# A change to a kernel

A Trainium2 kernel in Tile for eight cores. Each change is traced through the code before it is run; then its result is given, and at the end why.

## The inputs

From the reference program:

~~~python
kernel_name = 'mk_macaron_d1_jaxref_r8_542a7a'
_drawn_inputs = setup_float32
def setup_float32(seed: int=0):
    np.random.seed(seed)
    _w = jnp.asarray
    def _L0_attn_setup():
        import jax, jax.numpy as jnp
        import numpy as np
        B, L, D, H = (4, 128, 128, 16)
        HD = D // H
        MAX_LEN = 128
        SCALE = HD ** 0.5
        def _rel_idx(seq_len):
            r = jnp.arange(seq_len)
            dist = r[None, :] - r[:, None]
            return jnp.clip(dist, -MAX_LEN, MAX_LEN) + MAX_LEN
        key = jax.random.key(0)
        ks = jax.random.split(key, 7)
        sd = 1.0 / np.sqrt(D)
        x = jax.random.normal(ks[0], (B, L, D), dtype=jnp.float32)
        Wq = jax.random.normal(ks[1], (D, D), dtype=jnp.float32) * sd
        Wk = jax.random.normal(ks[2], (D, D), dtype=jnp.float32) * sd
        Wv = jax.random.normal(ks[3], (D, D), dtype=jnp.float32) * sd
        Wo = jax.random.normal(ks[4], (D, D), dtype=jnp.float32) * sd
        pek = jax.random.normal(ks[5], (2 * MAX_LEN + 1, HD), dtype=jnp.float32) / np.sqrt(HD)
        pev = jax.random.normal(ks[6], (2 * MAX_LEN + 1, HD), dtype=jnp.float32) / np.sqrt(HD)
        return {'x': x, 'Wq': Wq, 'Wk': Wk, 'Wv': Wv, 'Wo': Wo, 'pek': pek, 'pev': pev}
    _L0_attn_in = _L0_attn_setup()
    def _L0_ffn_setup():
        import jax, jax.numpy as jnp
        import numpy as np
        B, S, D = (4, 512, 128)
        DD = 4 * D
        N_EXPERTS = 8
        CAPACITY = 1.0
        LN_EPS = 1e-05
        key = jax.random.key(0)
        ks = jax.random.split(key, 8)
        s1 = 1.0 / np.sqrt(D)
        s2 = 1.0 / np.sqrt(DD)
        return {'x': jax.random.normal(ks[0], (B, S, D), jnp.float32), 'gate_w': jax.random.normal(ks[1], (N_EXPERTS, D), jnp.float32) * 0.02, 'ln_w': jnp.ones((D,), jnp.float32), 'ln_b': jnp.zeros((D,), jnp.float32), 'fc1s': jax.random.normal(ks[2], (N_EXPERTS, DD, D), jnp.float32) * s1, 'b1s': jax.random.normal(ks[3], (N_EXPERTS, DD), jnp.float32) * s1, 'fc2s': jax.random.normal(ks[4], (N_EXPERTS, D, DD), jnp.float32) * s2, 'b2s': jax.random.normal(ks[5], (N_EXPERTS, D), jnp.float32) * s2}
    _L0_ffn_in = _L0_ffn_setup()
    _d = {'L0_attn_x': _L0_attn_in['x'], 'L0_attn_Wq': _L0_attn_in['Wq'], 'L0_attn_Wk': _L0_attn_in['Wk'], 'L0_attn_Wv': _L0_attn_in['Wv'], 'L0_attn_Wo': _L0_attn_in['Wo'], 'L0_attn_pek': _L0_attn_in['pek'], 'L0_attn_pev': _L0_attn_in['pev'], 'L0_ffn_gate_w': _L0_ffn_in['gate_w'], 'L0_ffn_ln_w': _L0_ffn_in['ln_w'], 'L0_ffn_ln_b': _L0_ffn_in['ln_b'], 'L0_ffn_fc1s': _L0_ffn_in['fc1s'], 'L0_ffn_b1s': _L0_ffn_in['b1s'], 'L0_ffn_fc2s': _L0_ffn_in['fc2s'], 'L0_ffn_b2s': _L0_ffn_in['b2s']}
    _x0 = _d['L0_attn_x']
    _d['L0_attn_x'] = jax.random.normal(jax.random.fold_in(jax.random.key(0), 1), (16, 256, 128), dtype=_x0.dtype)
    del _x0
    return _d
def setup_float32(seed=0):
    import zlib
    import numpy as np
    out = dict(_drawn_inputs(seed))
    spreads = {'L0_ffn_ln_w': (1.0, 0.6), 'L0_ffn_ln_b': (0.0, 0.8)}
    factors = {'L0_ffn_b1s': 8.0, 'L0_ffn_b2s': 8.0}
    for name, (base, spread) in spreads.items():
        noise = np.random.default_rng([zlib.crc32(name.encode()), seed]).standard_normal(out[name].shape)
        drawn = base * np.exp(spread * noise) if base else spread * noise
        out[name] = jnp.asarray(drawn.astype(out[name].dtype))
    for name, factor in factors.items():
        out[name] = (out[name] * factor).astype(out[name].dtype)
    return out
def setup_inputs():
    return {k: jnp.asarray(v).astype(jnp.bfloat16) for k, v in setup_float32(0).items()}
~~~

## The kernel

This version passes the check below. Parts that the changes do not touch are left out, as marked.

~~~python
import numpy as np
import concourse.bass as bass
from concourse import mybir
F32 = mybir.dt.float32
F16 = mybir.dt.float16
BF = mybir.dt.bfloat16
ACT = mybir.ActivationFunctionType
ALU = mybir.AluOpType
AX = mybir.AxisListType
GROUPS = [list(range(8))]
EPS = 1e-5
ROUNDS = 6
# ... lines 13 to 23 left out
def bcast(ap, dim, n):
    return ap.unsqueeze(dim).broadcast_to(list(ap.shape[:dim]) + [n] + list(ap.shape[dim:]))
def setup(k):
    nc, tc, cst, stg, ps, ins = k.nc, k.tc, k.cst, k.stg, k.ps, k.ins
    k.x_sb = cst.tile([128, 4, 128], BF, name="x_sb")
    fc1n = stg.tile([128, 4, 128], BF, name="fc1n")
    fc2n = stg.tile([128, 512], BF, name="fc2n")
    gln = stg.tile([10, 128], BF, name="gln")
    b1n = stg.tile([8, 512], BF, name="b1n")
    b2n = stg.tile([8, 128], BF, name="b2n")
    wn = {n: stg.tile([128, 128], BF, name="n" + n) for n in ("Wq", "Wk", "Wv", "Wo")}
    ekn = stg.tile([128, 3, 2, 64], BF, name="ekn")
    k.pvn = pvn = stg.tile([128, 2048], BF, name="pvn")
# ... lines 37 to 43 left out
    nc.sync.dma_start(out=b2n[:], in_=ins["L0_ffn_b2s"][:, :])
    for n in ("Wq", "Wk", "Wv", "Wo"):
        nc.sync.dma_start(out=wn[n][:], in_=ins["L0_attn_" + n][:, :])
# ... lines 47 to 51 left out
    k.idb = cst.tile([128, 128], BF, name="idb")
    nc.gpsimd.memset(k.idb[:], 0.0)
    nc.gpsimd.affine_select(k.idb[:], k.idb[:], pattern=[[-1, 128]], compare_op=ALU.not_equal, fill=1.0, base=0, channel_multiplier=1)
    k.idf = cst.tile([128, 128], F32, name="idf")
    nc.gpsimd.memset(k.idf[:], 0.0)
    nc.gpsimd.affine_select(k.idf[:], k.idf[:], pattern=[[-1, 128]], compare_op=ALU.not_equal, fill=1.0, base=0, channel_multiplier=1)
# ... lines 58 to 63 left out
    k.hmr = stg.tile([128, 16], F32, name="hmr")
# ... lines 65 to 67 left out
    jint = stg.tile([128, 1], mybir.dt.int32, name="jint")
# ... lines 69 to 73 left out
    ones = stg.tile([128, 128], BF, name="ones")
# ... lines 75 to 77 left out
    warm = stg.tile([1, 1], F32, name="warm")
    k.warm = warm
    nc.scalar.activation(warm[:], k.ones1[0:1, 0:1], ACT.Exp)
    xTp = ps.tile([128, 4, 128], BF, name="xTp", tag="mid")
    for i in range(4):
        nc.tensor.transpose(xTp[:, i, :], k.x_sb[:, i, :], k.idb[:])
    k.xT0 = cst.tile([128, 4, 128], BF, name="xT0")
    nc.scalar.copy(k.xT0[:], xTp[:])
    w1 = stg.tile([128, 512], BF, name="w1")
    w2 = stg.tile([128, 512], BF, name="w2")
    t1 = ps.tile([128, 4, 128], BF, name="t1", tag="mid")
    for a in range(4):
        nc.tensor.transpose(t1[:, a, :], fc1n[:, a, :], k.idb[:])
    nc.scalar.copy(w1[:], t1[:].rearrange("p a f -> p (a f)"))
# ... lines 92 to 95 left out
    def gate_consts():
        tg = ps.tile([128, 10], BF, name="tg", tag="sm")
        nc.tensor.transpose(tg[:], gln[:], k.idb[0:10, 0:10])
        nc.vector.tensor_copy(k.gwB[:], tg[:, 0:8])
        nc.vector.tensor_copy(gl[:], tg[:])
        gs = ps.tile([128, 8], F32, name="gs", tag="sm")
# ... lines 102 to 104 left out
    def send1():
        cc, s1 = k.cc, k.sems.pop(0)
        i1 = cc.remote_dma_broadcast_einops(k.W1[:], w1[:], remote_sem=s1, repeat="R p f -> S p R f")
        cc.wait_inc(s1, i1, acquire=[k.W1[:]])
    k.send1 = send1
    def send2():
        t2 = ps.tile([128, 4, 128], BF, name="t2", tag="mid")
        f2 = fc2n[:].rearrange("d (p a) -> d a p", a=4)
        for a in range(4):
            nc.tensor.transpose(t2[:, a, :], f2[:, a, :], k.idb[:])
        nc.scalar.copy(w2[:], t2[:].rearrange("p a f -> p (a f)"))
        cc, s2 = k.cc, k.sems.pop(0)
        i2 = cc.remote_dma_broadcast_einops(k.W2[:], w2[:], remote_sem=s2, repeat="R p f -> S p R f")
        cc.wait_inc(s2, i2, acquire=[k.W2[:]])
    k.send2 = send2
    def tables():
# ... lines 121 to 123 left out
        jf = stg.tile([128, 1], F32, name="jf")
        nc.vector.tensor_copy(jf[:], jint[:])
        k.jst = cst.tile([128, ROUNDS], F32, name="jst")
        for r in range(ROUNDS):
            nc.vector.tensor_scalar(k.jst[:, r:r + 1], jf[:], float(WAYS) ** -(r + 1), None, op0=ALU.mult)
    k.tables = tables
    def biases():
        k.b1T = cst.tile([128, 4, 8], F32, name="b1T")
        tb1 = ps.tile([128, 4, 8], BF, name="tb1", tag="mid")
        b1v = b1n[:].rearrange("e (p a) -> e a p", a=4)
        for a in range(4):
            nc.tensor.transpose(tb1[:, a, :], b1v[:, a, :], k.idb[0:8, 0:8])
        nc.vector.tensor_copy(k.b1T[:], tb1[:])
    k.biases = biases
    def tps(dst, src, rows, cols, tag="sm"):
# ... lines 139 to 162 stand in the diff
        mr = stg.tile([128, 8], F32, name="mr")
        nc.vector.tensor_reduce(mr[:], k.hmr[:].rearrange("p (c m) -> p m c", m=8), axis=AX.X, op=ALU.max)
        k.mrev = cst.tile([128, 64], F32, name="mrev")
        nc.vector.tensor_copy(k.mrev[:].rearrange("p (q r) -> p q r", r=8), bcast(mr[:], 1, 8))
        k.bm = cst.tile([128, 2], F32, name="bm")
        nc.vector.tensor_reduce(k.bm[:], hm.rearrange("p (r b s) -> p b r s", b=2, s=2), axis=AX.XY, op=ALU.max)
        rbm = stg.tile([128, 8], F32, name="rbm")
        nc.vector.tensor_reduce(rbm[:], hm.rearrange("p (c s) -> p c s", s=2), axis=AX.X, op=ALU.max)
        hs = stg.tile([128, 16], F32, name="hs")
        nc.vector.tensor_reduce(hs[:], k.idf[:].rearrange("p (c h) -> p h c", h=16), axis=AX.X, op=ALU.max)
        k.SelZ = cst.tile([128, 8, 16, 8], BF, name="SelZ")
        k.WqR = cst.tile([128, 16, 8, 8], BF, name="WqR")
        nc.gpsimd.tensor_copy(k.WqR[:], bcast(k.WqT.rearrange("p (h d) -> p h d", d=8), 2, 8))
        hsb = stg.tile([128, 16, 8], BF, name="hsb")
        nc.gpsimd.tensor_copy(hsb[:], bcast(hs[:], 2, 8))
        k.hsb, k.rbm = hsb, rbm
    k.consts_m = consts_m
    def consts_z():
        nc.gpsimd.tensor_tensor(k.SelZ[:].rearrange("p c h d -> p c (h d)"), bcast(k.hsb[:].rearrange("p h d -> p (h d)"), 1, 8), bcast(k.rbm[:], 2, 128), op=ALU.mult)
    k.consts_z = consts_z
    def consts_b(after):
        nc.vector.tensor_copy(pvn[0:1, 0:1], after)
# ... lines 185 to 196 stand in the diff
    k.consts_p = consts_p
    def consts_c():
        k.EK = cst.tile([128, 384], BF, name="EK")
        t = ps.tile([128, 3, 128], BF, name="tek", tag="sm")
        for t_ in range(3):
            nc.tensor.transpose(t[:, t_, :], ekn[:, t_].rearrange("p c d -> p (c d)"), k.idb[:])
        nc.vector.tensor_copy(k.EK[:], t[:].rearrange("p t c -> p (t c)"))
    k.consts_c = consts_c
    k.WoZ = cst.tile([128, 8, 128], BF, name="WoZ")
    def consts_d(dq=0):
        t = ps.tile([128, 4, 128], BF, name="tz", tag="sm")
        for j in range(4):
            nc.tensor.transpose(t[:, j, :], k.wor[:, 4 * dq + j].rearrange("o c h -> o (c h)"), k.idb[:])
# ... lines 210 to 212 left out
def warm(k, n, tag="big"):
    t = k.ps.tile([128, 512], F32, name="warm", tag=tag)
    for _ in range(n):
        k.nc.tensor.matmul(t[:], lhsT=k.idb[:], rhs=k.xT0[:].rearrange("p i t -> p (i t)"), start=True, stop=True, skip_group_check=True)
def stats(k, x, two):
# ... lines 218 to 227 left out
    if two:
        nc.vector.scalar_tensor_tensor(ve[:, 1], ve[:, 0], EPS, mv[:, :, 1], op0=ALU.mult, op1=ALU.add)
# ... lines 230 to 234 left out
def ffn(k, x, xs, xT, xout, first):
    nc, tc, wk, ps = k.nc, k.tc, k.wk, k.ps
    mv, rs = stats(k, xs, True)
    if not first:
        k.nc.scalar.copy(x[:], xs[:])
    if first:
        k.send1()
        k.gate_consts()
    lg = ps.tile([128, 4, 8], F32, name="lg", tag="sm")
    for i in range(4):
        nc.tensor.matmul(lg[:, i, :], lhsT=xT[:, i, :], rhs=k.gwB[:] if first else k.gwT, start=True, stop=True)
    mg = wk.tile([128, 4, 8], F32, name="mg", tag="mg")
    warm(k, 3 if first else 6)
    nc.vector.tensor_tensor(mg[:], bcast(mv[:, :, 0], 2, 8), bcast(k.gsum[:], 1, 4), op=ALU.mult)
    nc.vector.tensor_tensor(mg[:], lg[:], mg[:], op=ALU.subtract)
    mx = wk.tile([128, 4], F32, name="mx", tag="mx")
    nc.vector.tensor_reduce(mx[:], mg[:], axis=AX.X, op=ALU.max)
    ex = wk.tile([128, 4, 8], F32, name="ex", tag="ex")
    nc.vector.tensor_tensor(ex[:], mg[:], bcast(mx[:], 2, 8), op=ALU.subtract)
    if first:
        k.biases()
        k.send2()
        warm(k, 3)
        k.tables()
    ab = wk.tile([128, 3, 4], F32, name="ab", tag="ab")
    nc.vector.scalar_tensor_tensor(ab[:, 2], mv[:, :, 0], -1.0, rs[:, 1], op0=ALU.mult, op1=ALU.mult)
    yn = wk.tile([128, 4, 128], BF, name="yn", tag="yn")
    tpy = ps.tile([128, 512], BF, name="tpy", tag="mid")
    for i in range(4):
        if i % 2 == 0:
            nc.vector.tensor_scalar(yn[:, i, :], x[:, i, :], mv[:, i, 0:1], rs[:, 1, i:i + 1], op0=ALU.subtract, op1=ALU.mult)
        else:
            nc.scalar.activation(yn[:, i, :], x[:, i, :], ACT.Identity, scale=rs[:, 1, i:i + 1], bias=ab[:, 2, i:i + 1])
    for i in (0, 2, 1, 3):
# ... lines 269 to 276 stand in the diff
    sm = wk.tile([128, 4], F32, name="sm_", tag="sm_")
    nc.vector.tensor_reduce(sm[:], ex[:], axis=AX.X, op=ALU.add)
    nc.vector.reciprocal(sm[:], sm[:])
    p = wk.tile([128, 8, 4], F32, name="p", tag="p")
    nc.vector.tensor_tensor(p[:], ex[:].rearrange("p i e -> p e i"), bcast(sm[:], 1, 8), op=ALU.mult)
    sr = wk.tile([128, 512], F32, name="sr", tag="sr")
    cn = wk.tile([128, ROUNDS], F16, name="cn", tag="cn")
    n = wk.tile([128, ROUNDS], F32, name="n", tag="n")
    ljs = wk.tile([128, ROUNDS], F32, name="ljs", tag="ljs")
    w = wk.tile([128, 8, 4], F32, name="w", tag="w")
    wT = wk.tile([32, 128], BF, name="wT", tag="wT")
# ... lines 288 to 295 left out
    def count(r):
        step = float(WAYS) ** -(r + 1)
        c = ps.tile([128, 16], F32, name="c", tag="sm")
# ... lines 299 to 301 left out
        if r + 1 < ROUNDS:
            nc.vector.tensor_scalar(th[:, r + 1:r + 2], n[:, r:r + 1], step, ljs[:, r:r + 1], op0=ALU.mult, op1=ALU.add)
        nc.vector.tensor_scalar(lo[:, r + 1:r + 2], n[:, r:r + 1], step, lo[:, r:r + 1], op0=ALU.mult, op1=ALU.add)
        if r + 1 < ROUNDS:
            compare(r + 1)
        else:
            inc = cc.remote_dma_broadcast_einops(tr[:], lo[0:1, ROUNDS:ROUNDS + 1], remote_sem=st, repeat="R p c -> S p (R c)")
            cc.wait_inc(st, inc, acquire=[tr[:]])
    def weigh():
        tb = ps.tile([128, 8], F32, name="tb", tag="sm")
        nc.tensor.matmul(tb[:], lhsT=k.ones1[:], rhs=tr[:], start=True, stop=True)
        nc.vector.tensor_tensor(w[:], p[:], bcast(tb[:], 2, 4), op=ALU.is_ge)
        nc.vector.tensor_tensor(w[:], w[:], p[:], op=ALU.mult)
    def weigh_t():
        wTp = ps.tile([32, 128], F32, name="wTp", tag="sm")
        nc.tensor.transpose(wTp[:], w[:].rearrange("p e i -> p (e i)"), k.idf[:])
        nc.vector.tensor_copy(wT[:], wTp[:])
    oe = wk.tile([128, 8, 4, 128], BF, name="oe", tag="oe")
    os = wk.tile([128, 8, 4, 128], BF, name="os", tag="os")
    wb = [bcast(w[:, e, :], 2, 128) for e in range(8)]
# ... lines 322 to 338 stand in the diff
            o[e] = ps.tile([128, 4, 128], F32, name="o", tag="mid")[:]
        for j in range(2):
            a = 2 * f + j
# ... lines 342 to 348 stand in the diff
    nc.tensor.transpose(pTp[:], p[:].rearrange("p e i -> p (e i)"), k.idf[:])
    pT = wk.tile([32, 128], F32, name="pT", tag="pT")
    nc.vector.tensor_copy(pT[:], pTp[:])
    rcv, tr = k.rcv.pop(0), k.tr.pop(0)
    cc, sa, st = k.cc, k.sems.pop(0), k.sems.pop(0)
    inc = cc.remote_dma_broadcast_einops(rcv[:, :], pT[:], remote_sem=sa, rearrange="R (S a) t -> S R (a t)", sizes={"a": 4})
    cc.wait_inc(sa, inc, acquire=[rcv[:, :]])
    nc.vector.tensor_scalar(ab[:, 0], rs[:, 0], 0.5, 1.0, op0=ALU.mult, op1=ALU.add)
    nc.vector.scalar_tensor_tensor(ab[:, 1], mv[:, :, 0], -0.5, rs[:, 0], op0=ALU.mult, op1=ALU.mult)
    lo = wk.tile([128, ROUNDS + 1], F32, name="lo", tag="lo")
# ... lines 359 to 362 left out
    for i in range(4):
        nc.gpsimd.tensor_scalar(base[:, i, :], x[:, i, :], ab[:, 0, i:i + 1], ab[:, 1, i:i + 1], op0=ALU.mult, op1=ALU.add)
    if first:
        k.consts_b(pT[0:1, 0:1])
    up(1)
    warm(k, 4, "sm")
    for u in range(16):
# ... lines 370 to 372 left out
        for ev in at.get(u, ()):
            if ev == "s":
                spread()
            elif ev == "w":
                weigh()
                for e in range(5):
                    (nc.gpsimd if e < 3 else nc.vector).tensor_tensor(os[:, e], oe[:, e], wb[e], op=ALU.mult)
            elif ev == "t":
                weigh_t()
            elif isinstance(ev, str):
# ... lines 383 to 388 stand in the diff
            nc.vector.tensor_copy(oe[:, e], o[e])
        if u == 13:
            nc.vector.tensor_tensor(os[:, 6], o[6], wb[6], op=ALU.mult)
    for e in (5,):
        for i in range(4):
# ... lines 394 to 403 stand in the diff
    av = acc[:].rearrange("p (i d) -> p i d", i=4)
    for t in range(2):
        nc.vector.scalar_tensor_tensor(xout[:, 2 * t:2 * t + 2], av[:, 2 * t:2 * t + 2], 0.5, base[:, 2 * t:2 * t + 2], op0=ALU.mult, op1=ALU.add)
def attention(k, x, x2T):
    nc, wk, ps = k.nc, k.wk, k.ps
    mv, rs = stats(k, x, False)
    x1p = ps.tile([128, 4, 128], F32, name="x1p", tag="sm")
# ... lines 411 to 416 stand in the diff
    xb = wk.tile([128, 4, 128], BF, name="xb", tag="yn")
    for i in range(4):
        if i % 2 == 0:
# ... lines 420 to 433 stand in the diff
    KT = wk.tile([128, 2, 256], BF, name="KT", tag="KT")
    for f in range(2):
        nc.tensor.matmul(qp[:, f, :], lhsT=k.WqT, rhs=xh[:, f], start=True, stop=True)
    nc.scalar.copy(QT[:, 0], qp[:, 0])
    QX = wk.tile([128, 256, 2, 8], BF, name="QX", tag="QX")
    xu = xT[:].rearrange("d (b u q) -> d u q b", b=2, u=4)
    gq = {}
    def qx_mm(u):
        if u == 0:
            t = ps.tile([128, 8, 64, 2], F32, name="gq", tag="big")
            gq[u] = [t[:, 0:4], t[:, 4:8]]
        else:
            gq[u] = [ps.tile([128, 4, 64, 2], F32, name="gq", tag="mid")[:] for _ in range(2)]
        for h in range(8):
            for c in range(2):
                nc.tensor.matmul(gq[u][h // 4][64 * c:64 * c + 64, h % 4], lhsT=k.WqR[:, 8 * c + h].rearrange("p r d -> p (r d)"), rhs=xu[:, u],
                                 start=True, stop=True, skip_group_check=True, tile_position=(0, 64 * c))
    def qx(u, hh):
        dst = QX[:, 64 * u:64 * u + 64, :, 4 * hh:4 * hh + 4].rearrange("p q b h -> p h q b")
        nc.vector.tensor_tensor(dst, gq[u][hh], bcast(bcast(k.mrev[:], 1, 4), 3, 2), op=ALU.mult)
    QH = k.QH[:].rearrange("p (f h b q) -> p f h b q", f=2, h=8, b=2)
    def head(f, h, eng):
# ... lines 456 to 461 stand in the diff
    kp = ps.tile([128, 2, 256], F32, name="kp", tag="sm")
    for f in range(2):
        nc.tensor.matmul(kp[:, f, :], lhsT=k.WkT, rhs=xh[:, f], start=True, stop=True)
    qx_mm(1)
    for h in range(4):
        head(0, h, "a")
    head(0, 4, "v")
    head(0, 5, "v")
    head(0, 6, "v")
    head(0, 7, "v")
# ... lines 472 to 477 stand in the diff
        for kt in range(half + 1):
            P[half, kt] = wk.tile([128, 128, 32], BF, name="P%d%d" % (half, kt), tag="P", bufs=3)
    units = [(u, kt, t) for u in range(4) for kt in reversed(range(u // 2 + 1)) for t in range(2)]
    Ss = {}
    def scores(n):
        u, kt, t = units[n]
        q0 = 64 * u + 32 * t
        Ss[n] = S = ps.tile([128, 2, 512], F32, name="S", tag="big")
        Sc = S[:].rearrange("p c (q b h) -> p c b q h", b=2, h=8)
        for b in range(2):
            for c in range(2):
                nc.tensor.matmul(Sc[:, c, b], lhsT=KTv[64 * c:64 * c + 64, kt, b],
                                 rhs=QH[64 * c:64 * c + 64, u // 2, :, b, q0 % 128:q0 % 128 + 32].rearrange("p h q -> p q h"),
                                 start=(b == 0), stop=False, skip_group_check=True, tile_position=(64 * c, 0))
        for j in range(4):
            q = q0 + 8 * j
            w0 = 128 * kt - q + 255
            for c in range(2):
                nc.tensor.matmul(S[:, c, 128 * j:128 * j + 128], lhsT=k.EK[64 * c:64 * c + 64, w0:w0 + 128],
                                 rhs=QX[64 * c:64 * c + 64, q:q + 8].rearrange("p q b h -> p (q b h)"), start=False, stop=True,
                                 skip_group_check=True, tile_position=(64 * c, 0))
    def exps(n):
        u, kt, t = units[n]
        half = u // 2
        qh = 64 * (u % 2) + 32 * t
        Pt = P[half, kt][:, qh:qh + 32, :]
        nc.scalar.activation(Pt.rearrange("p q (b c h) -> p c (q b) h", b=2, c=2), Ss[n][:].rearrange("p c (x h) -> p c x h", h=8), ACT.Exp, scale=float(8.0 ** -0.5))
        if kt == half:
            nc.gpsimd.affine_select(Pt, Pt, pattern=[[1, 32], [0, 32]], compare_op=ALU.is_ge, fill=0.0, base=qh, channel_multiplier=-1)
    OT = wk.tile([128, 2, 256], BF, name="OT", tag="OT")
    Rl = wk.tile([128, 8, 2, 64], BF, name="Rl", tag="Rl")
    rrm = wk.tile([128, 2, 64], F32, name="rrm", tag="rrm")
    rr = wk.tile([128, 64], F32, name="rr", tag="rr")
    rh = wk.tile([128, 2, 64], BF, name="rh", tag="rh")
    R, O, rcs = {}, {}, {}
    def relv(u, a, kts=None):
        half = u // 2
        kts = range(half, -1, -1) if kts is None else kts
        if (u, a) not in R:
            R[u, a] = ps.tile([128, 8, 33], F32, name="R", tag="mid")
        for j in range(8):
            q4 = 16 * u + 8 * a + j
            q1 = q4 % 32
# ... lines 521 to 541 stand in the diff
        for kt in (range(half, -1, -1) if kts is None else kts):
            for b in bs:
                for h in range(4):
# ... lines 545 to 551 stand in the diff
                for t in range(2):
                    nc.tensor.matmul(rc[:, b, :, r], lhsT=k.SelZ[:, 2 * r + b].rearrange("p h d -> p (h d)"), rhs=rh[:, t, 32 * half:32 * half + 32],
# ... lines 554 to 559 stand in the diff
        for t in range(4):
            nc.tensor.matmul(vp[:, t, :], lhsT=xT[:, 128 * t:128 * t + 128], rhs=k.WvT, start=True, stop=True)
        vv = vp[:].rearrange("p t (g h d) -> p t g h d", g=4, h=4)
        V4 = k.V1[:].rearrange("p t (g h) m -> p t g h m", h=4)
# ... lines 564 to 582 stand in the diff
    for f in after[1]:
        f()
    for n in range(12):
        exps(n)
        if n == 10:
            relv(3, 0, [0])
        if n + 2 < 12:
            scores(n + 2)
            for f in after.get(n + 2, ()):
                f()
    relv(3, 1, [0])
    def check():
        ok = wk.tile([128, 2, 64], BF, name="ok", tag="ok")
        oks = wk.tile([128, 2], F32, name="oks", tag="oks")
# ... lines 597 to 603 stand in the diff
    okp = ps.tile([1, 2], F32, name="okp", tag="big")
    nc.tensor.matmul(okp[:], lhsT=k.onesf[:], rhs=oks[:], start=True, stop=True)
# ... lines 606 to 613 stand in the diff
    for r in range(4):
        nc.tensor.matmul(yv[r].rearrange("p (b q) -> p b q", b=2), lhsT=k.WoT, rhs=OTv[:, r], start=True, stop=False, skip_group_check=True)
    for d in range(8):
        for r in range(4):
            nc.tensor.matmul(yv[r], lhsT=k.WoZ[32 * r:32 * r + 32, d, :], rhs=Rl[32 * r:32 * r + 32, d].rearrange("p b q -> p (b q)"),
                             start=False, stop=(d == 7), skip_group_check=True, tile_position=(32 * r, 0))
    xo = ps.tile([128, 4, 128], F32, name="xo", tag="sm")
    for rp in range(2):
        nc.vector.tensor_tensor(x2T[:, 2 * rp:2 * rp + 2, :], ys[rp][:, :, 0:128], x1T[:, 2 * rp:2 * rp + 2, :], op=ALU.add)
# ... lines 623 to 629 stand in the diff
    sk = nc.dram_tensor("sl_s", [2, 128, 512], F32)
    pk = nc.dram_tensor("sl_p", [2, 128, 512], BF)
    ska, pka = sk[:, :, :], pk[:, :, :]
    bad = nc.values_load(k.flag[:], min_val=0, max_val=2)
    with tc.If(bad > 0):
        zero = wk.tile([128, 512], BF, name="zero", tag="zero")
        nc.vector.memset(zero[:], 0.0)
        for h in range(2):
            nc.sync.dma_start(out=pk[h], in_=zero[:])
        for t, W in enumerate((k.WqT, k.WkT, k.WvT)):
            pr = ps.tile([128, 512], F32, name="pr", tag="mid")
            nc.tensor.matmul(pr[:], lhsT=W, rhs=xT[:], start=True, stop=True)
            sb = wk.tile([128, 2, 256], BF, name="sb", tag="sb", bufs=2)
            nc.vector.tensor_copy(sb[:], pr[:].rearrange("p (b q) -> p b q", b=2))
            nc.sync.dma_start(out=qkv[t].rearrange("(b p) q -> p b q", b=2), in_=sb[:])
        with tc.For_i(0, 32, 1) as i:
            t3 = wk.tile([8, 3, 256], BF, name="t3", tag="t3")
            nc.sync.dma_start(out=t3[:], in_=qkv[:, bass.ds(i * 8, 8), :].rearrange("t d q -> d t q"))
            vt = ps.tile([128, 2, 8], BF, name="vt", tag="mid")
            for kt in range(2):
                nc.tensor.transpose(vt[:, kt], t3[:, 2, 128 * kt:128 * kt + 128], k.idb[0:8, 0:8])
            vk = wk.tile([128, 2, 8], BF, name="vk", tag="vk")
            nc.vector.tensor_copy(vk[:], vt[:])
            os = wk.tile([8, 256], BF, name="os8", tag="os8")
            for f in range(2):
                S = ps.tile([128, 2, 256], F32, name="S2", tag="mid")
                q8 = t3[:, 0, 128 * f:128 * f + 128]
                nc.tensor.matmul(S[:, 0], lhsT=q8, rhs=k.EK[0:8, 7:263], start=True, stop=True, skip_group_check=True)
                nc.tensor.matmul(S[:, 1], lhsT=q8, rhs=t3[:, 1, :], start=True, stop=True, skip_group_check=True)
                rl = wk.tile([128, 512], F32, name="rl", tag="rl")
                nc.vector.memset(rl[:, 256:512], 0.0)
                nc.vector.tensor_copy(rl[:, 0:256], S[:, 0])
                nc.sync.dma_start(out=sk[f], in_=rl[:])
                sc = wk.tile([128, 256], F32, name="sc", tag="sc")
                nc.sync.dma_start(out=sc[:], in_=bass.AP(tensor=ska.tensor, offset=ska.offset + 65536 * f + 255 - 128 * f, ap=[[511, 128], [1, 256]]))
                nc.vector.tensor_tensor(sc[:], sc[:], S[:, 1], op=ALU.add)
                nc.gpsimd.affine_select(sc[:], sc[:], pattern=[[-1, 256]], compare_op=ALU.is_ge, fill=-1e37, base=128 * f, channel_multiplier=1)
                mx = wk.tile([128, 4], F32, name="mx2", tag="mx2")
                nc.vector.tensor_reduce(mx[:, 0:1], sc[:], axis=AX.X, op=ALU.max)
                nc.vector.tensor_scalar(sc[:], sc[:], mx[:, 0:1], None, op0=ALU.subtract)
                p = wk.tile([128, 256], F32, name="p2", tag="p2")
                nc.scalar.activation(p[:], sc[:], ACT.Exp, scale=float(8.0 ** -0.5), accum_out=mx[:, 1:2])
                nc.vector.reciprocal(mx[:, 2:3], mx[:, 1:2])
                pb = wk.tile([128, 256], BF, name="pb", tag="pb")
                nc.vector.tensor_scalar(pb[:], p[:], mx[:, 2:3], None, op0=ALU.mult)
                nc.sync.dma_start(out=bass.AP(tensor=pka.tensor, offset=pka.offset + 65536 * f + 255 - 128 * f, ap=[[511, 128], [1, 256]]), in_=pb[:])
                pj = wk.tile([128, 256], BF, name="pj", tag="pj")
                nc.sync.dma_start(out=pj[:], in_=pk[f, :, 0:256])
                pt = ps.tile([128, 4, 128], BF, name="pt", tag="mid")
                for j in range(2):
                    nc.tensor.transpose(pt[:, j], pb[:, 128 * j:128 * j + 128], k.idb[:])
                    nc.tensor.transpose(pt[:, 2 + j], pj[:, 128 * j:128 * j + 128], k.idb[:])
                pts = wk.tile([128, 4, 128], BF, name="pts", tag="pts")
                nc.vector.tensor_copy(pts[:], pt[:])
                o = ps.tile([8, 128], F32, name="o8", tag="mid")
                for j, lt in enumerate((vk[:, 0], vk[:, 1], k.pvn[:, 0:8], k.pvn[:, 1024:1032])):
                    nc.tensor.matmul(o[:], lhsT=lt, rhs=pts[:, j], start=(j == 0), stop=(j == 3))
                nc.vector.tensor_copy(os[:, 128 * f:128 * f + 128], o[:])
            nc.sync.dma_start(out=oT[bass.ds(i * 8, 8), :], in_=os[:])
        ot = wk.tile([128, 2, 256], BF, name="ot", tag="ot")
        nc.sync.dma_start(out=ot[:], in_=oT[:, :].rearrange("(b p) q -> p b q", b=2))
        nc.vector.tensor_copy(OT[:, :, 0:128], ot[:, :, 0:128])
# ... lines 692 to 698 stand in the diff
    k.nc, k.tc, k.ins = nc, tc, ins
    with (
        tc.tile_pool(name="cst", bufs=1) as cst,
        tc.tile_pool(name="stg", bufs=1) as stg,
        tc.tile_pool(name="wk", bufs=1) as wk,
        tc.tile_pool(name="ps", bufs=2, space=bass.MemoryType.PSUM) as ps,
    ):
        k.cst, k.stg, k.wk, k.ps = cst, stg, wk, ps
        k.W1 = cst.tile([128, 8, 512], BF, name="W1")
        k.W2 = cst.tile([128, 8, 512], BF, name="W2")
        k.rcv = [nc.dram_tensor("rcv%d" % t, [8, 512], F32) for t in range(2)]
        k.tr = [cst.tile([1, 8], F32, name="tr%d" % t) for t in range(2)]
        every = [cst.tile([128, 8, 256], BF, name="every%d" % t) for t in range(2)]
        x1 = cst.tile([128, 4, 128], F32, name="x1")
        x2 = cst.tile([128, 4, 128], F32, name="x2")
        x2T = cst.tile([128, 4, 128], F32, name="x2T")
        x3 = cst.tile([128, 4, 128], BF, name="x3")
        k.QH = cst.tile([128, 4096], BF, name="QH")
        outsb = [k.W1[:], k.W2[:], every[0][:], every[1][:]] + [t[:, :] for t in k.rcv + k.tr]
# ... lines 718 to 724 stand in the diff
            k.cc, k.sems = cc, list(cc.sems)
            setup(k)
            ffn(k, k.x_sb, k.x_sb, k.xT0, x1, True)
            if STAGE >= 2:
                xo = attention(k, x1, x2T)
                if STAGE == 2:
                    nc.scalar.copy(x2[:], xo[:])
            if STAGE >= 3:
                ffn(k, x2, xo, x2T, x3, False)
            else:
                nc.vector.tensor_copy(x3[:], (x1 if STAGE == 1 else x2)[:])
            sf = k.sems[-2:]
            for t in range(2):
                inc = cc.remote_dma_broadcast_einops(every[t][:], x3[:, 2 * t:2 * t + 2].rearrange("p t d -> p (t d)"), remote_sem=sf[t], repeat="R p f -> S p R f")
# ... lines 739 to 744 left out
~~~

## The check

Each version is built for the chip and then run in the instruction-level simulator with its race detector on. The run must end, and the outputs must be finite and agree with the reference within bounds. A version can fail by a data race, a semaphore race, a deadlock, NaN or inf, wrong values, a read of memory that it has not written, or a refusal by the build. The simulator fills memory that was never written with NaN and refuses most reads of bytes that still belong to an earlier tile. Tile gives a tile its slot at its first write; tiles of one tag take their slots in the order in which the code first writes them, while other ready work may be reordered; a deadlock over slots is found when the kernel is built.

## Change 1, to the kernel above

~~~diff
--- before.py
+++ after.py
@@ -139,24 +139,26 @@
         t = ps.tile([cols, rows], BF, name="tp", tag=tag)
         nc.tensor.transpose(t[:], src, k.idb[0:rows, 0:rows])
         nc.vector.tensor_copy(dst, t[:])
+    k.im = stg.tile([32, 4], F32, name="im")
+    k.rep = stg.tile([8, 32], BF, name="rep")
+    def consts_x():
+        nc.vector.tensor_reduce(k.im[:], k.idf[0:32, 0:32].rearrange("p (e i) -> p i e", i=4), axis=AX.X, op=ALU.max)
+        nc.vector.tensor_copy(k.rep[:].rearrange("p (e i) -> p e i", i=4), bcast(k.idf[0:8, 0:8], 2, 4))
+    k.consts_x = consts_x
     def consts_a():
-        im = stg.tile([32, 4], F32, name="im")
-        nc.vector.tensor_reduce(im[:], k.idf[0:32, 0:32].rearrange("p (e i) -> p i e", i=4), axis=AX.X, op=ALU.max)
         b2p = ps.tile([32, 128], F32, name="b2p", tag="sm")
-        rep = stg.tile([8, 32], BF, name="rep")
-        nc.vector.tensor_copy(rep[:].rearrange("p (e i) -> p e i", i=4), bcast(k.idf[0:8, 0:8], 2, 4))
-        nc.tensor.matmul(b2p[:], lhsT=rep[:], rhs=b2n[:], start=True, stop=True)
+        nc.tensor.matmul(b2p[:], lhsT=k.rep[:], rhs=b2n[:], start=True, stop=True)
         k.b2x = cst.tile([32, 4, 128], BF, name="b2x")
-        nc.vector.tensor_tensor(k.b2x[:], bcast(b2p[:], 1, 4), bcast(im[:], 2, 128), op=ALU.mult)
+        nc.vector.tensor_tensor(k.b2x[:], bcast(b2p[:], 1, 4), bcast(k.im[:], 2, 128), op=ALU.mult)
     k.consts_a = consts_a
     def qkvo():
         k.WT = cst.tile([128, 4, 128], BF, name="WT")
         t = ps.tile([128, 4, 128], BF, name="tw", tag="sm")
         for j, n in enumerate(("Wq", "Wk", "Wv", "Wo")):
             nc.tensor.transpose(t[:, j, :], wn[n][:], k.idb[:])
-        nc.scalar.copy(k.WT[:], t[:])
+        nc.vector.tensor_copy(k.WT[:], t[:])
         k.WqT, k.WkT, k.WvT, k.WoT = [k.WT[:, j, :] for j in range(4)]
-    k.qkvo = qkvo
+    k.consts_q = qkvo
     def consts_m():
         k.mcol = cst.tile([128, 8], F32, name="mcol")
         nc.vector.tensor_reduce(k.mcol[:], hm.rearrange("p (c m) -> p m c", m=8), axis=AX.X, op=ALU.max)
@@ -185,12 +187,12 @@
         for c in range(2):
             nc.sync.dma_start(out=ekn[:, :, c, :], in_=bass.AP(tensor=ta.tensor, offset=ta.offset, ap=[[8, 128], [1024, 3], [1, 64]]))
         nc.sync.dma_start(out=pvn[:], in_=bass.AP(tensor=ta.tensor, offset=ta.offset + 391 * 8 + 56, ap=[[8, 128], [1, 2048]]))
+        k.wor = stg.tile([128, 8, 8, 16], BF, name="wor")
+        nc.gpsimd.tensor_copy(k.wor[:], bcast(wn["Wo"][:].rearrange("o (h d) -> o d h", d=8), 2, 8))
         k.PVS = cst.tile([128, 64, 33], BF, name="PVS")
         nc.gpsimd.memset(k.PVS[:, :, 32:33], 1.0)
         k.V1 = cst.tile([128, 4, 16, 32], BF, name="V1")
         nc.gpsimd.memset(k.V1[:], 0.0)
-        k.wor = stg.tile([128, 8, 8, 16], BF, name="wor")
-        nc.gpsimd.tensor_copy(k.wor[:], bcast(wn["Wo"][:].rearrange("o (h d) -> o d h", d=8), 2, 8))
     k.consts_b = consts_b
     def consts_p():
         nc.gpsimd.tensor_copy(k.PVS[:, :, 0:32], pvn[:].rearrange("p (c m) -> p c m", m=32))
@@ -269,8 +271,6 @@
         nc.tensor.transpose(tpy[:, i * 128:(i + 1) * 128], yn[:, i, :], k.idb[:])
     nc.vector.tensor_tensor(ex[:], ex[:], bcast(rs[:, 0], 2, 8), op=ALU.mult)
     nc.scalar.activation(ex[:], ex[:], ACT.Exp)
-    if first:
-        k.qkvo()
     nc.scalar.activation(k.warm[:], k.ones1[0:1, 0:1], ACT.Gelu_apprx_tanh)
     yT = wk.tile([128, 512], BF, name="yT", tag="yT")
     nc.vector.tensor_scalar(yT[:], tpy[:], k.lnT[:, 0:1], k.lnT[:, 1:2], op0=ALU.mult, op1=ALU.add)
@@ -322,17 +322,21 @@
     hs, hT, o = {}, {}, {}
     def up(u):
         e, f = u // 2, u % 2
-        hs[u] = h = ps.tile([128, 2, 512], F32, name="h", tag="big")
+        if u:
+            h = ps.tile([128, 2, 512], F32, name="h", tag="big")
+            hs[u] = [h[:, j, :] for j in range(2)]
+        else:
+            hs[u] = [ps.tile([128, 512], F32, name="h", tag="mid")[:] for _ in range(2)]
         for j in range(2):
             a = 2 * f + j
-            nc.tensor.matmul(h[:, j, :], lhsT=k.W1[:, e, 128 * a:128 * a + 128], rhs=yT[:], start=True, stop=True)
+            nc.tensor.matmul(hs[u][j], lhsT=k.W1[:, e, 128 * a:128 * a + 128], rhs=yT[:], start=True, stop=True)
     def gelu(u):
         e, f = u // 2, u % 2
         if f == 0:
             hT[e] = wk.tile([128, 4, 512], BF, name="hT", tag="hT", bufs=3)
         for j in range(2):
             a = 2 * f + j
-            nc.scalar.activation(hT[e][:, a, :], hs[u][:, j, :], ACT.Gelu_apprx_tanh, bias=k.b1T[:, a, e:e + 1])
+            nc.scalar.activation(hT[e][:, a, :], hs[u][j], ACT.Gelu_apprx_tanh, bias=k.b1T[:, a, e:e + 1])
     def down(u):
         e, f = u // 2, u % 2
         if f == 0:
@@ -342,7 +346,8 @@
             for i in range(4):
                 nc.tensor.matmul(o[e][:, i, :], lhsT=hT[e][:, a, i * 128:(i + 1) * 128], rhs=k.W2[:, e, 128 * a:128 * a + 128],
                                  start=(a == 0 and i == 0), stop=(a == 3), skip_group_check=True)
-    acc = None
+    def gather(e):
+        nc.tensor.matmul(acc[:], lhsT=k.idb[:], rhs=os[:, e].rearrange("p i d -> p (i d)"), start=False, stop=False, skip_group_check=True)
     at = k.slots[0 if first else 1]
     up(0)
     pTp = ps.tile([32, 128], F32, name="pTp", tag="sm")
@@ -383,6 +388,12 @@
                 getattr(k, "consts_" + ev)()
             else:
                 count(ev)
+        if u == 15:
+            acc = ps.tile([128, 512], F32, name="acc", tag="sm")
+            nc.tensor.matmul(acc[:], lhsT=wT[:], rhs=k.b2x[:].rearrange("p i d -> p (i d)"), start=True, stop=False, skip_group_check=True)
+            gather(3)
+            gather(4)
+            gather(0)
         down(u)
         e = u // 2
         if u % 2 and e < 6:
@@ -394,10 +405,8 @@
             nc.scalar.activation(os[:, e, i], oe[:, e, i], ACT.Copy, scale=w[:, e, i:i + 1])
     if first:
         nc.scalar.activation(k.warm[:], hT[7][0:1, 3, 0:1], ACT.Exp)
-    acc = ps.tile([128, 512], F32, name="acc", tag="sm")
-    nc.tensor.matmul(acc[:], lhsT=wT[:], rhs=k.b2x[:].rearrange("p i d -> p (i d)"), start=True, stop=False, skip_group_check=True)
-    for e in (0, 1, 3, 4, 6, 2, 5):
-        nc.tensor.matmul(acc[:], lhsT=k.idb[:], rhs=os[:, e].rearrange("p i d -> p (i d)"), start=False, stop=False, skip_group_check=True)
+    for e in (6, 1, 5, 2):
+        gather(e)
     for t in range(2):
         nc.vector.tensor_tensor(os[:, 7, 2 * t:2 * t + 2], o[7][:, 2 * t:2 * t + 2], wb[7][:, 2 * t:2 * t + 2], op=ALU.mult)
         nc.tensor.matmul(acc[:, 256 * t:256 * t + 256], lhsT=k.idb[:], rhs=os[:, 7, 2 * t:2 * t + 2].rearrange("p i d -> p (i d)"), start=False, stop=True, skip_group_check=True)
@@ -411,6 +420,7 @@
     for i in range(4):
         nc.tensor.transpose(x1p[:, i, :], x[:, i, :], k.idf[:])
     x1T = wk.tile([128, 4, 128], F32, name="x1T", tag="x1T")
+    nc.scalar.copy(x1T[:], x1p[:])
     warm(k, 6)
     nb = wk.tile([128, 4], F32, name="nb", tag="nb")
     nc.vector.scalar_tensor_tensor(nb[:], mv[:, :, 0], -1.0, rs[:, 0], op0=ALU.mult, op1=ALU.mult)
@@ -420,14 +430,14 @@
             nc.vector.tensor_scalar(xb[:, i, :], x[:, i, :], mv[:, i, 0:1], rs[:, 0, i:i + 1], op0=ALU.subtract, op1=ALU.mult)
         else:
             nc.scalar.activation(xb[:, i, :], x[:, i, :], ACT.Identity, scale=rs[:, 0, i:i + 1], bias=nb[:, i:i + 1])
-    nc.scalar.copy(x1T[:], x1p[:])
     tpx = ps.tile([128, 4, 128], BF, name="tpa", tag="sm")
     for i in (0, 2, 1, 3):
         nc.tensor.transpose(tpx[:, i, :], xb[:, i, :], k.idb[:])
     xT = wk.tile([128, 512], BF, name="xT", tag="yT")
-    xTv = xT[:].rearrange("d (c r) -> d r c", r=4)
-    nc.vector.tensor_copy(xTv[:, 0:4:2], tpx[:, 0:4:2])
-    nc.scalar.copy(xTv[:, 1:4:2], tpx[:, 1:4:2])
+    xTv = xT[:].rearrange("d (b c r) -> d b r c", b=2, r=4)
+    tpv = tpx[:].rearrange("d r (b c) -> d b r c", b=2)
+    nc.vector.tensor_copy(xTv[:, 0], tpv[:, 0])
+    nc.scalar.copy(xTv[:, 1], tpv[:, 1])
     xh = xT[:].rearrange("d (b f q) -> d f b q", b=2, f=2)
     qp = ps.tile([128, 2, 256], F32, name="qp", tag="sm")
     QT = wk.tile([128, 2, 256], BF, name="QT", tag="QT")
@@ -456,6 +466,8 @@
         src = QT[:, f].rearrange("p (b q) -> p b q", b=2)
         if eng == "v":
             nc.vector.tensor_scalar(QH[:, f, h], src, k.mcol[:, h:h + 1], None, op0=ALU.mult)
+        elif eng == "p":
+            nc.gpsimd.tensor_tensor(QH[:, f, h], src, bcast(bcast(k.mcol[:, h:h + 1], 1, 2)[:, :, 0], 2, 128), op=ALU.mult)
         else:
             nc.scalar.activation(QH[:, f, h], src, ACT.Copy, scale=k.mcol[:, h:h + 1])
     qx_mm(0)
@@ -472,6 +484,8 @@
     qx(0, 0)
     qx(0, 1)
     nc.scalar.copy(KT[:, 0], kp[:, 0])
+    nc.scalar.copy(QT[:, 1], qp[:, 1])
+    nc.scalar.copy(KT[:, 1], kp[:, 1])
     KTv = KT[:].rearrange("p f (b q) -> p f b q", b=2)
     P = {}
     for half in range(2):
@@ -521,21 +535,25 @@
             for kt in kts:
                 nc.tensor.matmul(R[u, a][:, j, :], lhsT=P[half, kt][:, 4 * q1:4 * q1 + 4, :].rearrange("p r c -> p (r c)"),
                                  rhs=k.PVS[:, 63 - q4 + 32 * kt, :], start=(j == 0 and kt == half), stop=(kt == 0), skip_group_check=True)
-    def relv_out(u, check=None):
+    def relv_rec(u, check=None):
         sl = slice(16 * u, 16 * u + 16)
         for a in range(2):
             nc.vector.reciprocal(rr[:, 16 * u + 8 * a:16 * u + 8 * a + 8], R[u, a][:, :, 32])
+        c = check() if check else None
         nc.vector.tensor_copy(rh[:, 0, sl], rr[:, sl])
         nc.vector.tensor_tensor(rh[:, 1, sl], rr[:, sl], rh[:, 0, sl], op=ALU.subtract)
-        c = check() if check else None
-        nc.vector.tensor_tensor(rrm[:, :, sl], bcast(rr[:, sl], 1, 2), bcast(k.bm[:], 2, 16), op=ALU.mult)
-        for a in range(2):
-            s8 = slice(16 * u + 8 * a, 16 * u + 8 * a + 8)
-            for r in range(4):
-                pr = slice(32 * r, 32 * r + 32)
-                src = R[u, a][pr, :, 8 * (3 - r):8 * (3 - r) + 8].rearrange("p q m -> p m q")
-                nc.vector.tensor_tensor(Rl[pr, :, :, s8], bcast(src, 2, 2), bcast(rrm[pr, :, s8], 1, 8), op=ALU.mult)
         return c
+    def relv_mul(u, a):
+        s8 = slice(16 * u + 8 * a, 16 * u + 8 * a + 8)
+        nc.vector.tensor_tensor(rrm[:, :, s8], bcast(rr[:, s8], 1, 2), bcast(k.bm[:], 2, 8), op=ALU.mult)
+        for r in range(4):
+            pr = slice(32 * r, 32 * r + 32)
+            src = R[u, a][pr, :, 8 * (3 - r):8 * (3 - r) + 8].rearrange("p q m -> p m q")
+            nc.vector.tensor_tensor(Rl[pr, :, :, s8], bcast(src, 2, 2), bcast(rrm[pr, :, s8], 1, 8), op=ALU.mult)
+    def relv_out(u):
+        relv_rec(u)
+        relv_mul(u, 0)
+        relv_mul(u, 1)
     def content(half, kts=None, bs=range(2)):
         if half not in O:
             O[half] = ps.tile([128, 2, 128], F32, name="O", tag="sm")
@@ -545,7 +563,7 @@
                     for g in range(4):
                         nc.tensor.matmul(O[half][32 * g:32 * g + 32, b, :], lhsT=k.V1[:, 2 * b + kt, 4 * g + h, :], rhs=P[half, kt][:, :, 16 * b + 4 * g + h],
                                          start=(b == 0 and h == 0 and kt == half), stop=(h == 3 and kt == 0), skip_group_check=True, tile_position=(0, 32 * g))
-    def content_out(half):
+    def content_out(half, between=None):
         rc = ps.tile([128, 2, 32, 4], F32, name="rc", tag="sm")
         for b in range(2):
             for r in range(4):
@@ -554,6 +572,8 @@
                                      start=(t == 0), stop=(t == 1), skip_group_check=True)
         rcs = wk.tile([128, 2, 128], F32, name="rcs", tag="rcs", bufs=2)
         (nc.vector.tensor_copy if half == 0 else nc.scalar.copy)(rcs[:], rc[:].rearrange("p b q r -> p b (q r)"))
+        if between:
+            between()
         nc.vector.tensor_tensor(OT[:, :, 128 * half:128 * half + 128], O[half][:], rcs[:], op=ALU.mult)
     def values():
         vp = ps.tile([128, 4, 128], F32, name="vp", tag="sm")
@@ -564,19 +584,17 @@
         for h in range(4):
             nc.vector.tensor_copy(V4[:, :, :, h, 8 * h:8 * h + 8], vv[:, :, :, h, :])
     def heads1():
-        nc.vector.tensor_copy(QT[:, 1], qp[:, 1])
-        nc.vector.tensor_copy(KT[:, 1], kp[:, 1])
         for h in range(8):
-            head(1, h, "v")
+            head(1, h, "p" if h < 2 else "v")
     after = {
         1: [lambda: qx(1, 0), lambda: qx(1, 1), lambda: qx_mm(2), heads1, lambda: qx(2, 0), lambda: qx(2, 1)],
-        3: [values],
         4: [lambda: qx_mm(3), lambda: qx(3, 0), lambda: qx(3, 1)],
+        5: [values],
         6: [lambda: relv(0, 0), lambda: relv(0, 1), lambda: relv_out(0)],
-        7: [lambda: relv(1, 0), lambda: relv(1, 1), lambda: relv_out(1)],
-        8: [lambda: content(0), lambda: content_out(0)],
+        8: [lambda: relv(1, 0), lambda: relv(1, 1), lambda: relv_out(1)],
+        9: [lambda: content(0), lambda: content_out(0)],
         10: [lambda: relv(2, 0), lambda: relv(2, 1), lambda: relv_out(2)],
-        11: [lambda: relv(3, 0, [1]), lambda: relv(3, 1, [1]), lambda: content(1, [1])],
+        11: [lambda: content(1, [1]), lambda: relv(3, 0, [1]), lambda: relv(3, 1, [1])],
     }
     scores(0)
     scores(1)
@@ -597,7 +615,7 @@
         nc.vector.tensor_scalar(ok[:, 0], rr[:], 2.0 ** -100, None, op0=ALU.is_ge, op1=ALU.add, accum_out=oks[:, 0:1])
         nc.vector.tensor_scalar(ok[:, 1], rr[:], 2.0 ** 60, None, op0=ALU.is_le, op1=ALU.add, accum_out=oks[:, 1:2])
         return oks
-    oks = relv_out(3, check)
+    oks = relv_rec(3, check)
     content(1, [0], range(1))
     bad = wk.tile([1, 2], F32, name="bad", tag="bad")
     k.flag = wk.tile([1, 1], mybir.dt.int32, name="flag", tag="flag")
@@ -606,8 +624,10 @@
     content(1, [0], range(1, 2))
     nc.vector.tensor_scalar(bad[:], okp[:], 8191.5, None, op0=ALU.is_lt)
     nc.vector.tensor_tensor(k.flag[:], bad[:, 0:1], bad[:, 1:2], op=ALU.add)
-    guarded(k, xT, OT, O[1], rh, Rl)
-    content_out(1)
+    guarded(k, xT, OT, O[1], rh, rr, Rl, [R[3, 0], R[3, 1]])
+    content_out(1, lambda: relv_mul(3, 0))
+    relv_mul(3, 1)
+    warm(k, 2)
     OTv = OT[:].rearrange("p b (q r) -> p r b q", r=4)
     ys = [ps.tile([128, 2, 512], F32, name="y", tag="big") for _ in range(2)]
     yv = [ys[r // 2][:, r % 2, 0:128] for r in range(4)]
@@ -623,7 +643,7 @@
         for i in range(2 * rp, 2 * rp + 2):
             nc.tensor.transpose(xo[:, i, :], x2T[:, i, :], k.idf[:])
     return xo
-def guarded(k, xT, OT, O1, rh, Rl):
+def guarded(k, xT, OT, O1, rh, rr, Rl, Rs):
     nc, tc, wk, ps = k.nc, k.tc, k.wk, k.ps
     qkv = nc.dram_tensor("sl_qkv", [3, 256, 256], BF)
     oT = nc.dram_tensor("sl_o", [256, 256], BF)
@@ -692,7 +712,10 @@
         nc.vector.tensor_copy(O1[:], ot[:, :, 128:256])
         nc.vector.memset(rh[:, 0, 32:64], 1.0)
         nc.vector.memset(rh[:, 1, 32:64], 0.0)
+        nc.vector.memset(rr[:], 0.0)
         nc.vector.memset(Rl[:], 0.0)
+        for R in Rs:
+            nc.vector.memset(R[:], 0.0)
 def kernel(tc, ins, outs):
     nc = tc.nc
     k = Ctx()
@@ -718,7 +741,7 @@
         ET = mybir.EngineType
         four = {ET.Pool, ET.PE, ET.DVE, ET.Activation}
         k.slots = [
-            {0: ["s"], 1: ["d"], 2: ["m"], 3: [0], 4: [1], 5: ["p", "e"], 6: [2], 7: [3], 8: ["c", "z", "a"], 9: [4], 10: [5], 12: ["w"], 13: ["t"]},
+            {0: ["s"], 1: ["q"], 2: ["m"], 3: [0], 4: [1], 5: ["p", "c"], 6: [2], 7: [3, "x"], 8: ["d", "z", "a"], 9: [4], 10: [5], 11: ["e"], 12: ["w"], 13: ["t"]},
             {0: ["s"], 3: [0], 4: [1], 6: [2], 7: [3], 9: [4], 10: [5], 12: ["w"], 13: ["t"]},
         ]
         with tc.collective(replica_groups=GROUPS, shared_outs=outsb, sems=8) as cc, tc.manual_schedule(engines=four):
~~~

### Trace

**Step 1. The hunks.**
- h1: `k.im` and `k.rep` move to `setup`, and new `consts_x` fills them. `consts_a` reads them. `qkvo` becomes `k.consts_q`, with its PSUM copy now on vector.
- h2: `k.wor` is created and copied earlier inside `consts_b`, on gpsimd.
- h3: the call `k.qkvo()` leaves `ffn`.
- h4: `up(0)` takes two one-bank tiles of tag `mid` instead of one two-bank `big` tile. `hs[u]` becomes a list. `gather(e)` is new.
- h5, h6: `acc` (tag `sm`) is opened at `u == 15` and gathers 3, 4, 0. After the loop it gathers 6, 1, 5, 2.
- h7, h8: the `x1T` copy moves up. `xT` is split by batch half instead of by r parity.
- h9, h10: head engine `"p"` on gpsimd. The `QT[:, 1]` and `KT[:, 1]` copies move to scalar, earlier.
- h11: `relv_out` is split into `relv_rec` and `relv_mul`.
- h12, h13: `content_out` gains `between`. The `after` table is reordered.
- h14, h15: the u = 3 product moves behind `guarded`, and a `warm(k, 2)` is added.
- h16, h17: `guarded` takes `rr` and `Rs`, and sets them to zero inside the `If`.
- h18: the slot table changes.

**Step 2. New names and slot order (h1, h2, h3, h18).** Is anything read before it is written? `"q"` at u = 1 reaches `getattr(k, "consts_" + ev)` and sets `k.WqT`. The first later reader is `consts_m` at u = 2 (`k.WqT.rearrange`). `"x"` at u = 7 writes `k.im` and `k.rep`, and `"a"` at u = 8 reads them. `"d"` at u = 8 reads `k.wor`, which `consts_b` writes before the loop. `"c"` at u = 5 reads `ekn`, loaded by the DMAs of `consts_b`. `"e"` is bound in left-out lines, but the old table called it too. No read comes ahead of its writer.

**Step 3. `up(0)` in `mid` (h4).** Each tile is [128, 512] F32 = 2048 bytes, one bank. The pool has `bufs=2`: `big` holds 2 × 2 banks, `mid` 2 and `sm` 2, which makes 8 banks. Before `up(0)` the last `mid` tile is `tpy`, which the `yT` `tensor_scalar` reads. The two h tiles wait for that and for the older tile. The next `mid` tile is `o[0]`, whose matmul needs `hT[0]`, which the reads of `gelu(0)` produce. Those same reads free the h slots, so there is no cycle. The index `hs[u][j]` gives a [128, 512] view for both kinds of tile.

**Step 4. `acc` (h5, h6).** Are all eight experts summed, each after its write? At u = 12, `"w"` writes `os[:, 0..4]`. `oe` for e = 4 was written after `down(9)`, so the inputs exist. At u = 13, `weigh_t` writes `wT`. At u = 15 the bias matmul uses `start=True` over the full bank, then 3, 4, 0. Later come 6 (written after `down(13)`), 1, 5, 2, and 7 in halves. That is the whole set, once each. The PSUM page of the Trainium skill says the first matmul with the start flag clears the bank's bits and later ones add. No second group shares that bank, because `o[7]` is in `mid`. The `sm` slot stays held until `xout`, and no printed `sm` tile is first written in between.

**Step 5. `xT` (h8).** The old index is `xT[4*c + r] = tpx[r, c]`, with c from 0 to 127. The new one is `xT[256*b + 4*c + r] = tpx[r, 64*b + c]`. For b = 1, c = 63, r = 3 that is 511 from column 127, the same as the old 4·127 + 3. Vector and scalar now read one bank, as parity halves did, and Tile orders same-bank accesses of two engines. The values are identical.

**Step 6. Head `"p"` and the early copies (h9, h10).** `k.mcol[:, h:h+1]` is [128, 1]. The inner `bcast` gives [128, 2, 1], the index gives [128, 2] and the outer one [128, 2, 128]. `src` is [128, 2, 128], and so is `QH[:, f, h]`. All operands are in SBUF, which matters because the skill's PSUM page bars GpSimd from PSUM. `qp[:, 1]` and `kp[:, 1]` are complete at the new place, since both loops over f precede it.

**Step 7. The split product and the `after` table (h11, h13).** `s8` is 8 wide, so `rrm[:, :, s8]` is [128, 2, 8], and the product against `Rl[pr, :, :, s8]` is [32, 8, 2, 8] on all operands. `after[8]` runs at n = 6, after units 2 and 3 were exponentiated. `after[9]` needs units 0 to 3. `after[10]` runs after `exps(8)` and needs 4 to 7. `after[11]` runs after `exps(9)` and needs 4, 5, 8, 9. For u = 0, 1, 2, `relv_out` still reads both R tiles to the end before the next pair is opened, so `mid` turns over there.

**Step 8. The u = 3 pair across `guarded` (h14, h15, h16).** Who holds the two `mid` slots when `guarded` starts? `relv(3, 0, [1])` and `relv(3, 1, [1])` open `R[3, 0]` and `R[3, 1]` by `ps.tile([128, 8, 33], F32, name="R", tag="mid")`. Each is 1056 bytes, padded to one bank, and neither has a `bufs` of its own. With `bufs=2` both slots are taken. Earlier holders (`gq`, then R of u = 2) are finished.

Formerly `oks = relv_out(3, check)` ran the last reads of both tiles before `guarded`. Now `relv_rec(3, check)` reads only column 32. The remaining reads are in `content_out(1, lambda: relv_mul(3, 0))` and `relv_mul(3, 1)`, both after `guarded(...)`. So neither slot can be released before the end of `guarded`.

**Step 9. Does `guarded` need a `mid` slot?** Its body holds `pr = ps.tile([128, 512], F32, name="pr", tag="mid")`, whose first write is the matmul with `lhsT=W`. `vt`, `S2`, `pt` and `o8` also carry `tag="mid"`. The diff leaves those lines unchanged. The first `pr` must wait for the release of `R[3, 0]`. That release depends on all accessors: the new `nc.vector.memset(R[:], 0.0)` at the tail of the same `If`, and `relv_mul(3, 0)` after it. The `If` is scheduled as one unit, so code after it cannot be pulled into it, and the memset follows `pr` through the data flow and the order of the block. `pr` waits on an instruction that can come only after `pr`. The runtime value of `bad` is irrelevant, since slots are assigned for the block at build.

**Step 10. Remaining places.** `rr` set to zero with R zero would give a finite `Rl` of zeros, so the fallback values are sound. `okp` uses `big`, and the `warm(k, 2)` tile does too; both are released by their own accessors. `O1` and `rc` share `sm`, two slots for two tiles.

**Step 11. Forecast.** The arithmetic and ordering changes look sound. The cycle in `mid`, with two live R tiles and `pr` inside the `If`, stands on every schedule and should be met while slots are assigned, before any simulation. The expected result is a deadlock reported by the build.

Verdict before the run: it deadlocks (chance of passing: 4 in 100).

### Result

The version deadlocked.

~~~text
concourse.bass_interp.DeadlockException: Deadlock detected!
Tile pr_1345 (needed by I-1346, InstMatmult from kernel.py::661) is waiting for a slot of tag 'mid' of pool 'ps' (bufs=2); all of that tag's slots are held by R_1244, R_1253.
If the tiles on a line above must be live at the same time, raise bufs= for their tag or give some of them another tag.
Core 0, ins I-1348, InstTensorCopy from kernel.py::663 deadlocked waiting for instruction I-1346, InstMatmult from kernel.py::661 to complete in instruction I-1348
Core 0, ins I-1349, InstDMACopy from kernel.py::664 deadlocked waiting for instruction I-1348, InstTensorCopy from kernel.py::663 to complete in instruction I-1349
Core 0, ins I-1351, InstMatmult from kernel.py::661 deadlocked waiting for instruction I-1346, InstMatmult from kernel.py::661 to start in instruction I-1351
Core 0, ins I-1353, InstTensorCopy from kernel.py::663 deadlocked waiting for instruction I-1351, InstMatmult from kernel.py::661 to complete in instruction I-1353
Core 0, ins I-1353, InstTensorCopy from kernel.py::663 deadlocked waiting for instruction I-1348, InstTensorCopy from kernel.py::663 to start in instruction I-1353
Core 0, ins I-1354, InstDMACopy from kernel.py::664 deadlocked waiting for instruction I-1353, InstTensorCopy from kernel.py::663 to complete in instruction I-1354
Core 0, ins I-1356, InstMatmult from kernel.py::661 deadlocked waiting for instruction I-1351, InstMatmult from kernel.py::661 to start in instruction I-1356
Core 0, ins I-1358, InstTensorCopy from kernel.py::663 deadlocked waiting for instruction
~~~

## Trying a fix

Step 9, resting on step 8, found this fault: `pr_1345`, needed by I-1346 at kernel.py::661, is the first `pr`, and `R_1244` and `R_1253` are `R[3, 0]` and `R[3, 1]`. The fallback's five `mid` tiles need a tag with free slots; `big` has two.

~~~diff
--- before.py
+++ after.py
@@ -658,5 +658,5 @@
             nc.sync.dma_start(out=pk[h], in_=zero[:])
         for t, W in enumerate((k.WqT, k.WkT, k.WvT)):
-            pr = ps.tile([128, 512], F32, name="pr", tag="mid")
+            pr = ps.tile([128, 512], F32, name="pr", tag="big")
             nc.tensor.matmul(pr[:], lhsT=W, rhs=xT[:], start=True, stop=True)
             sb = wk.tile([128, 2, 256], BF, name="sb", tag="sb", bufs=2)
@@ -666,5 +666,5 @@
             t3 = wk.tile([8, 3, 256], BF, name="t3", tag="t3")
             nc.sync.dma_start(out=t3[:], in_=qkv[:, bass.ds(i * 8, 8), :].rearrange("t d q -> d t q"))
-            vt = ps.tile([128, 2, 8], BF, name="vt", tag="mid")
+            vt = ps.tile([128, 2, 8], BF, name="vt", tag="big")
             for kt in range(2):
                 nc.tensor.transpose(vt[:, kt], t3[:, 2, 128 * kt:128 * kt + 128], k.idb[0:8, 0:8])
@@ -673,5 +673,5 @@
             os = wk.tile([8, 256], BF, name="os8", tag="os8")
             for f in range(2):
-                S = ps.tile([128, 2, 256], F32, name="S2", tag="mid")
+                S = ps.tile([128, 2, 256], F32, name="S2", tag="big")
                 q8 = t3[:, 0, 128 * f:128 * f + 128]
                 nc.tensor.matmul(S[:, 0], lhsT=q8, rhs=k.EK[0:8, 7:263], start=True, stop=True, skip_group_check=True)
@@ -696,5 +696,5 @@
                 pj = wk.tile([128, 256], BF, name="pj", tag="pj")
                 nc.sync.dma_start(out=pj[:], in_=pk[f, :, 0:256])
-                pt = ps.tile([128, 4, 128], BF, name="pt", tag="mid")
+                pt = ps.tile([128, 4, 128], BF, name="pt", tag="big")
                 for j in range(2):
                     nc.tensor.transpose(pt[:, j], pb[:, 128 * j:128 * j + 128], k.idb[:])
@@ -702,5 +702,5 @@
                 pts = wk.tile([128, 4, 128], BF, name="pts", tag="pts")
                 nc.vector.tensor_copy(pts[:], pt[:])
-                o = ps.tile([8, 128], F32, name="o8", tag="mid")
+                o = ps.tile([8, 128], F32, name="o8", tag="big")
                 for j, lt in enumerate((vk[:, 0], vk[:, 1], k.pvn[:, 0:8], k.pvn[:, 1024:1032])):
                     nc.tensor.matmul(o[:], lhsT=lt, rhs=pts[:, j], start=(j == 0), stop=(j == 3))
~~~

The last `S` tiles and `okp` have their final readers before the `If`, and `warm` and `y` come after it, so both `big` slots can serve the fallback. Each moved tile fits in one bank, so PSUM stays at eight banks. `O1` keeps its `sm` slot and both R tiles keep `mid`. The remaining risk is a second fault hidden by the deadlock, such as a race across the `If`; the printed order shows none. Chance of passing: 88 in 100.

The patched version passed the check.

The pass confirms that the slot cycle is gone and that no second fault showed under the check; the patched version was not run on a chip. The patch cures the fault and gives up no part of the change. The run does not prove the five retagged lines one by one. Another place is `relv_mul(3, 0)` and `relv_mul(3, 1)` ahead of `guarded`, with both R tiles also left out of the tiles that `guarded` sets to zero, which would free both `mid` slots but take back part of the change.

## Why change 1 failed

The deciding rule comes from the language's release stage: a slot is freed only after all accessors of its tile, and that release is ordered when the kernel is built, whichever way the `If` would go. Before the change `oks = relv_out(3, check)` held the last accesses to both R tiles and stood ahead of `guarded`, so both `mid` slots were free for the fallback.

On a chip. The build stops while the instructions are being ordered, so no program exists and nothing reaches a chip.

The trace in hindsight. Steps 8 and 9 decided it, and both hold in their count of live tiles against slots.

One reason in step 9 is wrong: `nc.vector.memset(R[:], 0.0)` reads nothing computed from `pr`, so it does not follow `pr` through the data flow. The order of the block does settle its place: `tc.manual_schedule(engines=four)` keeps the vector instructions in the order written, in the body of the `If` too. The `relv_mul` reads behind the `If` are enough for the cycle.

Step 4's remark on `sm` between u = 15 and `xout` covers printed tiles only, and step 2's claim that no read comes ahead of its writer is not shown for `"e"`, whose body is left out. The pass of the patched version supports the closings in steps 2 to 7 and 10 as far as the check goes, except step 10's fallback values, since nothing printed shows that the `If` ran.

To carry over. When reads of a PSUM tile move past a conditional block, count the tag's slots held across the block: if all of them are, the block can first write no tile of that tag, whether or not the block would run.
